# A change to a kernel

A Trainium2 kernel in Tile. Each change is traced through the code before it is run; then its result is given, and at the end why.

## The inputs

The reference program's inputs, by name, type and shape:

~~~text
x: float32 [6250, 256]
src: int32 [100000]
dst: int32 [100000]
L0_gnn_Wq: float32 [256, 256]
L0_gnn_bq: float32 [256]
L0_gnn_Wk: float32 [256, 256]
L0_gnn_bk: float32 [256]
L0_gnn_Wv: float32 [256, 256]
L0_gnn_bv: float32 [256]
L0_gnn_Wo: float32 [256, 256]
L0_gnn_bo: float32 [256]
L0_gnn_W1: float32 [256, 512]
L0_gnn_b1: float32 [512]
L0_gnn_W2: float32 [512, 256]
L0_gnn_b2: float32 [256]
L0_gnn_bn1_g: float32 [256]
L0_gnn_bn1_b: float32 [256]
L0_gnn_bn2_g: float32 [256]
L0_gnn_bn2_b: float32 [256]
L1_gnn_w1: float32 [256, 512]
L1_gnn_b1: float32 [512]
L1_gnn_eps1: float32 []
L1_gnn_w2: float32 [512, 512]
L1_gnn_b2: float32 [512]
L1_gnn_eps2: float32 []
L1_gnn_w3: float32 [512, 256]
L1_gnn_b3: float32 [256]
L1_gnn_eps3: float32 []
~~~

## The kernel

This version passes the check below. Parts that the changes do not touch are left out, as marked.

~~~python
import math
from contextlib import ExitStack
from functools import partial
from types import SimpleNamespace
import concourse.bass as bass
import concourse.tile as tile
from concourse import mybir
from concourse._compat import with_exitstack
FT = mybir.dt.float32
BF = mybir.dt.bfloat16
I32 = mybir.dt.int32
AF = mybir.ActivationFunctionType
OP = mybir.AluOpType
AX = mybir.AxisListType
EN = mybir.EngineType
PSUM = bass.MemoryType.PSUM
DRAM = bass.MemoryType.DRAM
P = 128
NN = 6250
NE = 100000
D = 256
H = 8
C = D // H
BIG = 3.0e38
FB = 125
NFB = 50
# ... lines 27 to 32 stand in the diff
W0 = D + H
SPLIT = 112
DONE = [118 * c - 48 for c in range(NCK)]
PLAN = """
product4:2 s_e:1 flip:1 hot_b0:1 total2:3 add0:2 scan:1 apart0:1 own_v:3 back:1 into_h0:4 add1:2
top:1 lasts:0 att0:3 top0:1 add2:2 top1:1 add3:2 att1:3 top2:1 top3:1 into_h1:4 most:1 statistics:5
store_h:4 add4:2 by_tile:1 add5:2 none:1 largest:1 add6:2 with_own:1 plus_own:1 exponent:1 add7:2
product8:2 apart1:0 turn:3 node0:1 own_w0:1 hot_t0:1 add8:2 node1:1 product12:2 add9:2 node2:1
turned:3 node3:1 own_w1:1 own_s:0 at:1 hot0:0 add10:2 hot1:0 add11:2 add12:2 gathered0:1 add13:2
gathered1:1 add14:2 weight0:1 hot_t1:0 weight1:1 project0:3 weight2:1 weight3:1 project1:3 own_w2:1 exp_ps:1
total0:2 project2:3 total1:2 exp_g:1 product0:1 own_w3:1 project3:3 hot_b1:0
"""
NB = 49
NP = NB * P
LAST = NN - (NB - 1) * P
NT = 784
NEP = NT * P
PADKEY = NP
EP, ER = 112, 7
NCH = 16
UPC = 52
NU = NCH * UPC
NUK = 7
SLOTS = UPC * P
CLAMPED = "block numbers are clamped to the last block on the chip"
GROUPS = [range(g, min(g + 7, NB)) for g in range(0, NB, 7)]
@with_exitstack
def gnn_kernel(ctx: ExitStack, tc: tile.TileContext, a: dict, out: bass.AP):
    nc = tc.nc
    ctx.enter_context(nc.allow_non_contiguous_dma(reason="small loads of columns"))
    const = ctx.enter_context(tc.tile_pool(name="const", bufs=1))
    dram = ctx.enter_context(tc.tile_pool(name="dram", bufs=1, space=DRAM))
    iota = const.tile([P, P], FT, name="iota")
    nc.gpsimd.iota(iota, pattern=[[1, P]], base=0, channel_multiplier=0, allow_small_or_imprecise_dtypes=True)
    iota_p = const.tile([P, 1], FT, name="iota_p")
    nc.gpsimd.iota(iota_p, pattern=[[0, 1]], base=0, channel_multiplier=1, allow_small_or_imprecise_dtypes=True)
    ident = const.tile([P, P], FT, name="ident")
    nc.vector.tensor_scalar(ident, iota, iota_p, None, op0=OP.is_equal)
    ones = const.tile([P, P], FT, name="ones")
    nc.vector.memset(ones, 1.0)
    eps = const.tile([P, 1], FT, name="eps")
    nc.vector.memset(eps, 1e-5)
    def row(pool, name, ap, n):
        t = pool.tile([P, n], FT, name=name)
        nc.sync.dma_start(t, bass.AP(tensor=ap.tensor, offset=ap.offset, ap=[[0, P], [1, n]]))
        return t
    def column(pool, name, ap, n):
        t = pool.tile([P, n], FT, name=name)
        nc.sync.dma_start(t, ap.rearrange("(f p) -> p f", p=P))
        return t
    def weight(pool, name, aps):
        k = aps[0].shape[0] // P
        n = sum(ap.shape[1] for ap in aps)
        t = pool.tile([P, k, n], FT, name=name)
        at = 0
        for ap in aps:
            nc.scalar.dma_start(t[:, :, at : at + ap.shape[1]], ap.rearrange("(k p) n -> p k n", p=P))
            at += ap.shape[1]
        return t
    def halves(engine, to, of):
        for s in (slice(0, SPLIT), slice(SPLIT, FB)):
            engine.dma_start(to(s), of(s))
    def rows_of(ap, b, n=1):
        return ap[b * FB : (b + n) * FB, :].rearrange("(b p) d -> p b d", p=FB)
    def rsqrt(pool, name, var, n, rows=P):
        t = pool.tile([P, n], FT, name=name)
        nc.scalar.activation(t[:rows], var, AF.Sqrt, bias=eps[:rows])
        nc.vector.reciprocal(t[:rows], t[:rows])
        return t
    def layernorm(pool, xs, n):
        mv = pool.tile([P, n, 2], FT, name="ln_mv")
        for k in range(n):
            st = pool.tile([P, 6], FT, name="ln_st")
            nc.vector.bn_stats(st[:FB], xs[k])
            nc.vector.bn_aggr(mv[:FB, k, :], st[:FB])
        r = rsqrt(pool, "ln_r", mv[:FB, :, 1], n, FB)
        m = pool.tile([P, n], FT, name="ln_m")
        nc.vector.scalar_tensor_tensor(m[:FB], mv[:FB, :, 0], -1.0, r[:FB], op0=OP.mult, op1=OP.mult)
        return r, m
    src_t = const.tile([P, NUK * P], I32, name="src_t")
    loc_t = const.tile([P, NUK * P], FT, name="loc_t")
    fst_t = const.tile([P, NUK * P], FT, name="fst_t")
    nodes = const.tile([1, 56], I32, name="nodes")
    def by_chunk(t):
        return t[:, : NCK * CK].rearrange("p (c j) -> p c j", c=NCK)
    src_c, loc_c, lst_c = by_chunk(src_t), by_chunk(loc_t), by_chunk(fst_t)
    loc_d = dram.tile([NCK, CE], BF, name="loc_d")
    fst_d = dram.tile([NCK, CK, P], FT, name="fst_d")
    h_d = dram.tile([P, 2, NN], FT, name="h_d")
    vs_d = dram.tile([NN, W0], FT, name="vs_d")
    x1_d = dram.tile([NN, D], FT, name="x1_d")
    g0_d = dram.tile([NN, D], FT, name="g0_d")
    z_d = dram.tile([NN, 2 * D], FT, name="z_d")
    y_d = dram.tile([NN, D], FT, name="y_d")
    idx = tc.tile_pool(name="idx", bufs=1)
    cp = idx.__enter__()
    idx_ps = tc.tile_pool(name="idx_ps", bufs=1, space=PSUM)
    cps = idx_ps.__enter__()
    def edges(ap, at, rows, n, step=STEP):
        return bass.AP(tensor=ap.tensor, offset=ap.offset + at, ap=[[step, rows], [1, n]])
    def each(ap, at):
        return bass.AP(tensor=ap.tensor, offset=ap.offset + at, ap=[[STEP, 1], [STEP, NCK - 2]])
    def by_two(engine, to, of):
        for s in (slice(0, 48), slice(48, NCK)):
            engine.dma_start(to[s], of[s])
    src, dst = a["src"], a["dst"]
    srow = cp.tile([NCK, CE], I32, name="srow")
    nc.vector.memset(srow[:, :BACK], 0)
    krow = cp.tile([NCK, CE + 2], I32, name="krow")
    nc.vector.memset(krow[:, : BACK + 1], -1)
    nc.vector.memset(krow[:, CE + 1 :], PADKEY)
    at_n = cp.tile([NCK, 1], I32, name="at_n")
    nc.vector.memset(at_n, NN - LASTW)
    for c0, c1 in ((1, 49), (49, NCK - 1)):
        at, n = c0 * STEP, c1 - c0
        nc.scalar.dma_start(srow[c0:c1, :], edges(src, at - BACK, n, CE))
        nc.sync.dma_start(krow[c0:c1, :], edges(dst, at - BACK - 1, n, CE + 2))
        nc.sync.dma_start(at_n[c0:c1, :], edges(dst, at, n, 1))
    nc.scalar.dma_start(srow[0:1, BACK:], edges(src, 0, 1, CE - BACK))
    nc.sync.dma_start(krow[0:1, BACK + 1 :], edges(dst, 0, 1, CE + 1 - BACK))
    nc.scalar.dma_start(srow[NCK - 1 :, :], edges(src, NE - CE, 1, CE))
    nc.sync.dma_start(krow[NCK - 1 :, : CE + 1], edges(dst, NE - CE - 1, 1, CE + 1))
    nc.vector.memset(at_n[0:1, :], 0)
    nc.vector.memset(nodes[:, 0:1], 0)
    nc.vector.memset(nodes[:, NCK - 1 : NCK], NN - LASTW)
    nc.vector.memset(nodes[:, NCK:], NN)
    nc.sync.dma_start(nodes[:, 1 : NCK - 1], each(dst, STEP))
    ahead = cp.tile([1, NCK], I32, name="ahead")
    nc.vector.memset(ahead[:, 0:1], -1)
    nc.sync.dma_start(ahead[:, 1 : NCK - 1], each(dst, STEP - BACK - 1))
    nc.sync.dma_start(ahead[:, NCK - 1 :], edges(dst, NE - CE - 1, 1, 1))
    stop = cp.tile([1, 1], I32, name="stop")
    nc.sync.dma_start(stop, edges(dst, STEP * (NCK - 1), 1, 1))
    line = cp.tile([125, 801], I32, name="line")
# ... lines 167 to 181 left out
    lst = cp.tile([NCK, CK, P], FT, name="lst")
# ... lines 183 to 186 left out
    fst = cp.tile([NCK, CK, P], FT, name="fst")
# ... lines 188 to 192 left out
    for of, to in ((sf, src_c), (loc, loc_c), (lst.rearrange("c j e -> c (j e)"), lst_c)):
        for j0, j1 in ((0, 8), (8, CK)):
# ... lines 195 to 204 left out
    nc.vector.tensor_copy(nodes_f, nodes[:, : NCK + 1])
# ... lines 206 to 217 left out
    nc.vector.tensor_scalar(
        bad[:, 3 * NCK : 3 * NCK + 1], bad[:, 3 * NCK : 3 * NCK + 1], float(NN - LASTW), None, op0=OP.is_lt
    )
    nc.vector.tensor_scalar(
        bad[:, 3 * NCK + 1 :], nodes_f[:, NCK - 2 : NCK - 1], float(NN - P), None, op0=OP.is_gt
# ... lines 223 to 228 left out
    odd_i = cp.tile([1, 1], I32, name="odd_i")
    nc.vector.tensor_copy(odd_i, nodd)
    with (
        tc.tile_pool(name="s0w", bufs=1) as wp,
        tc.tile_pool(name="s0", bufs=2) as sp,
        tc.tile_pool(name="s0_ps", bufs=2, space=PSUM) as pp,
    ):
# ... lines 236 to 238 left out
        for k, name in enumerate(("L0_gnn_bq", "L0_gnn_bk")):
            ap = a[name]
            nc.sync.dma_start(
                b_qk[:, k * D : (k + 1) * D], bass.AP(tensor=ap.tensor, offset=ap.offset, ap=[[0, P], [1, D]])
# ... lines 243 to 276 left out
    flag = nc.values_load(
        odd_i[0:1, 0:1], min_val=0, max_val=NEP, skip_runtime_bounds_check_because="a count of edges and chunks"
# ... lines 279 to 281 left out
    t = SimpleNamespace(**{k: v for k, v in locals().items() if k not in ("t", "ctx")})
# ... lines 283 to 287 left out
def chunked(ctx, tc, a, out, t):
# ... lines 289 to 292 left out
    vs_d, x1_d, g0_d, z_d, y_d = t.vs_d, t.x1_d, t.g0_d, t.z_d, t.y_d
    sizes = [P] * (NCK - 1) + [LASTW]
    def first_nodes():
        got = {}
        def of(c, engine):
            if c in (0, NCK - 1):
                return 0 if c == 0 else NN - LASTW
            if c % 8 == 0 or c == 1:
                c0, c1 = c // 8 * 8, min(c // 8 * 8 + 8, NCK)
                if (engine, c) not in got:
                    _, regs = nc.values_load_multi_w_load_instructions(
                        t.nodes[0:1, c0:c1],
                        engines=[engine],
                        min_val=0,
                        max_val=NN - P,
                        skip_runtime_bounds_check_because="chunks whose rows go past the end take the general path",
                    )
                    got[engine, c] = True
                    got[engine] = regs
            return got[engine][c % 8]
        return of
    def ds(node, c):
        return bass.ds(node, sizes[c])
    def gather(to, table, c, j):
        nc.gpsimd.indirect_dma_start(
            out=to,
            out_offset=None,
            in_=table,
            in_offset=bass.IndirectOffsetOnAxis(ap=src_c[:, c, j : j + 1], axis=0),
        )
# ... lines 323 to 327 left out
    def one_hot(pool, rule, c, **more):
        hot = pool.tile([P, CK, P], FT, name="hot", **more)
        nc.vector.tensor_tensor(
            hot,
            rule[:, None, :P].to_broadcast([P, CK, P]),
            loc_c[:, c, :][:, :, None].to_broadcast([P, CK, P]),
# ... lines 334 to 338 left out
    def by_head(ap):
        return bass.AP(tensor=ap.tensor, offset=ap.offset, ap=[[P, CK], [0, H], [1, P]])
# ... lines 341 to 343 left out
    wp = l0.__enter__()
    h_t = wp.tile([P, 2, NN], FT, name="h_t")
# ... lines 346 to 351 left out
    parts = [(c0, min(512, NN - c0)) for c0 in range(0, NN, 512)]
    stats1 = wp.tile([P, 2, len(parts), 6], FT, name="stats1")
    stats2 = wp.tile([P, 2, len(parts), 6], FT, name="stats2")
    with (
        tc.tile_pool(name="att", bufs=2) as ap,
        tc.tile_pool(name="att_ps", bufs=2, space=PSUM) as pp,
        tc.tile_pool(name="att_rule", bufs=1, space=PSUM) as rp,
    ):
        rule, spare = ruler(rp)
        at_n = spare[:, : CK * 2 * H].rearrange("p (j h) -> p j h", j=CK)
# ... lines 362 to 365 left out
        halves_of = (slice(0, 8), slice(8, CK))
        steps = {}
        def step(f):
            steps[f.__name__] = f
            return f
        def substep(name, f):
            steps[name] = f
        def load(c):
            s = SimpleNamespace(c=c, rows=sizes[c], R=slice(0, sizes[c]))
            s.g = ap.tile([P, CK, W0], FT, name="g", bufs=4)
            for j in range(CK):
                gather(s.g[:, j, :], vs_d, c, j)
            s.fst = ap.tile([CK * H, P], FT, name="fst", bufs=3)
            nc.sync.dma_start(s.fst, by_head(t.fst_d[c]))
            node = first(c, EN.SP)
            s.own = ap.tile([P, W0], FT, name="own", bufs=5)
            nc.sync.dma_start(s.own[s.R], vs_d[ds(node, c), :])
            s.h_own = ap.tile([P, 2, P], FT, name="h_own", bufs=6)
            nc.sync.dma_start(s.h_own[:, :, s.R], t.h_d[:, :, ds(node, c)])
            s.loc_r = ap.tile([P, CE], BF, name="loc_r")
            nc.sync.dma_start(s.loc_r, t.loc_d[c : c + 1, :].to_broadcast([P, CE]))
            s.hot = ap.tile([P, CK, P], FT, name="hot", bufs=3)
            s.hot_b = ap.tile([P, CK, P], BF, name="hot_b")
            s.hot_t = ap.tile([P, CE], BF, name="hot_t")
            s.top = ap.tile([P, CK, H + 1], FT, name="top", bufs=3)
# ... lines 391 to 414 left out
        @step
        def s_e(s):
            s.s_e = ap.tile([P, CK, H], FT, name="s_e")
            nc.scalar.copy(s.s_e, s.g[:, :, D:])
        @step
        def flip(s):
            s.flip = pp.tile([P, P + CK * H], FT, name="flip", bufs=1)
            nc.tensor.transpose(s.flip[: CK * H, :P], s.s_e.rearrange("p j h -> p (j h)"), ident)
        @step
        def scan(s):
            s.up = ap.tile([CK * H, P], FT, name="up")
            nc.vector.tensor_tensor_scan(s.up, s.fst, s.flip[: CK * H, :P], -BIG, OP.add, OP.max)
        @step
        def back(s):
            nc.tensor.transpose(s.flip[:, P:], s.up, ident[: CK * H, : CK * H])
        @step
        def lasts(s):
            nc.scalar.copy(s.top[:, :, H], lst_c[:, s.c, :])
        @step
        def top(s):
            nc.vector.tensor_tensor(
                s.top[:, :, :H],
                s.flip[:, P:].rearrange("p (j h) -> p j h", h=H),
                lst_c[:, s.c, :][:, :, None].to_broadcast([P, CK, H]),
                op=OP.mult,
            )
            s.top3 = ap.tile([P, CK, 3, H + 1], BF, name="top3")
# ... lines 442 to 451 left out
        @step
        def most(s):
            s.most = pp.tile([P, CK, 3, H + 1], FT, name="most", bufs=1)
            for j in range(CK):
# ... lines 456 to 462 left out
        @step
        def own_s(s):
            nc.scalar.copy(s.node[s.R, 0, :], s.own[s.R, D:])
        @step
        def by_tile(s):
# ... lines 468 to 470 left out
            s.by_tile = ap.tile([P, CK, H], FT, name="by_tile")
# ... lines 472 to 474 left out
        @step
        def none(s):
            nc.vector.tensor_tensor(
                s.by_tile[s.R],
                s.by_tile[s.R],
                s.most[s.R, :, 1, H][:, :, None].to_broadcast([s.rows, CK, H]),
                op=OP.add,
            )
        @step
# ... lines 484 to 486 left out
        @step
        def with_own(s):
            nc.vector.tensor_tensor(s.top_s, s.top_s, s.own[s.R, D:], op=OP.max)
        @step
        def plus_own(s):
            nc.vector.tensor_tensor(s.top_s, s.top_s, s.own[s.R, D:], op=OP.add)
        @step
# ... lines 494 to 496 left out
        @step
# ... lines 498 to 500 left out
        @step
        def own_w1(s):
            leaky(s.w_own[s.R])
        @step
        def own_w2(s):
            nc.vector.tensor_tensor(s.w_own[s.R], s.w_own[s.R], s.top_s, op=OP.subtract)
        @step
        def own_w3(s):
            nc.scalar.activation(s.w_own[s.R], s.w_own[s.R], AF.Exp)
        @step
        def at(s):
            s.at_ps = pp.tile([P, 2, 512], FT, name="at_ps", bufs=1)
            s.at_e = s.at_ps[:, :, : 48 * H].rearrange("p q (j k h) -> p q j k h", j=8, k=3)
            for j in range(CK):
# ... lines 515 to 529 left out
        @step
        def weight0(s):
            nc.vector.tensor_tensor(s.s_e, s.s_e, at_n[:, :, :H], op=OP.add)
        @step
        def weight1(s):
            leaky(s.s_e)
        @step
        def weight2(s):
            nc.vector.tensor_tensor(s.s_e, s.s_e, at_n[:, :, H:], op=OP.subtract)
        @step
        def weight3(s):
            nc.vector.tensor_scalar(s.s_e, s.s_e, 0.0, None, op0=OP.min)
        @step
        def exp_ps(s):
            s.w_e = s.at_e[:, :, :, 0, :H]
            for q, js in enumerate(halves_of):
                nc.scalar.activation(s.w_e[:, q, : js.stop - js.start], s.s_e[:, js, :], AF.Exp)
        @step
        def exp_g(s):
            nc.scalar.activation(s.g[:, :, D:], s.s_e, AF.Exp)
        def product(s, j0):
            n = min(4, CK - j0)
# ... lines 552 to 558 left out
        def add_up(s, j):
            if j == 0:
                s.acc = pp.tile([P, W0], FT, name="acc")
            nc.tensor.matmul(s.acc, s.hot[:, j, :], s.g[:, j, :], start=j == 0, stop=j == CK - 1)
        for k in range(2):
            substep(f"gathered{k}", partial(gathered, q=k))
        for k in range(0, CK, 4):
            substep(f"product{k}", partial(product, j0=k))
        for k in range(CK):
            substep(f"add{k}", partial(add_up, j=k))
        @step
# ... lines 570 to 572 left out
        @step
        def total1(s):
            nc.vector.reciprocal(s.total[s.R], s.total[s.R])
        @step
# ... lines 577 to 580 left out
        @step
# ... lines 582 to 584 left out
        @step
# ... lines 586 to 588 left out
        @step
        def att1(s):
            nc.vector.tensor_tensor(s.att[s.R], s.att[s.R], s.own[s.R, :D], op=OP.add)
        @step
# ... lines 593 to 596 left out
        @step
# ... lines 598 to 620 left out
        @step
        def store_h(s):
            nc.scalar.copy(h_t[:, :, ds(first(s.c, EN.Activation), s.c)], s.h_own[:, :, s.R])
        @step
        def statistics(s):
            done = NN if s.c == NCK - 1 else DONE[s.c + 1]
            while todo and sum(parts[todo[0]]) <= done:
                n = todo.pop(0)
# ... lines 629 to 631 left out
        plan = [(name, int(lag)) for name, _, lag in (w.partition(":") for w in PLAN.split())]
        assert len(plan) == len(steps) and {name for name, _ in plan} == set(steps)
        chunks = [load(0), load(1)]
        with tc.manual_schedule(engines={EN.PE, EN.DVE, EN.Activation}):
            for k in range(NCK + max(lag for _, lag in plan)):
                if 0 < k < NCK - 1:
                    chunks.append(load(k + 1))
                for name, lag in plan:
                    if 0 <= k - lag < NCK:
                        steps[name](chunks[k - lag])
    def batchnorm(name, stats):
        g = column(wp, name + "_g", a[f"L0_gnn_{name}_g"], 2)
        b = column(wp, name + "_b", a[f"L0_gnn_{name}_b"], 2)
        mv = wp.tile([P, 2, 2], FT, name=name + "_mv")
        for f in range(2):
            nc.vector.bn_aggr(mv[:, f, :], stats[:, f].rearrange("p c k -> p (c k)"))
        r = t.rsqrt(wp, name + "_r", mv[:, :, 1], 2)
        nc.vector.tensor_tensor(r, r, g, op=OP.mult)
        m = wp.tile([P, 2], FT, name=name + "_m")
        nc.vector.tensor_tensor(m, mv[:, :, 0], r, op=OP.mult)
        nc.vector.tensor_tensor(m, b, m, op=OP.subtract)
        return r, m
    r1, m1 = batchnorm("bn1", stats1)
    with tc.tile_pool(name="s1b", bufs=2) as sp, tc.tile_pool(name="s1b_ps", bufs=4, space=PSUM) as pp:
        for n, (c0, w) in enumerate(parts):
            for f in range(2):
                to = h_t[:, f, c0 : c0 + w]
                nc.vector.tensor_scalar(to, to, r1[:, f : f + 1], m1[:, f : f + 1], op0=OP.mult, op1=OP.add)
            hid = sp.tile([P, 4, 512], FT, name="hid")
            for f in range(4):
                ps = pp.tile([P, 512], FT, name="ps")
                for k in range(2):
                    nc.tensor.matmul(
                        ps[:, :w],
                        w_1[:, k, f * P : (f + 1) * P],
                        h_t[:, k, c0 : c0 + w],
                        start=k == 0,
                        stop=k == 1,
                    )
                nc.scalar.activation(hid[:, f, :w], ps[:, :w], AF.Relu, bias=b_1[:, f : f + 1])
            for f in range(2):
                ps = pp.tile([P, 512], FT, name="ps2")
                for k in range(4):
                    nc.tensor.matmul(
                        ps[:, :w], w_2[:, k, f * P : (f + 1) * P], hid[:, k, :w], start=k == 0, stop=k == 3
                    )
                to = h_t[:, f, c0 : c0 + w]
                nc.vector.scalar_tensor_tensor(to, ps[:, :w], b_2[:, f : f + 1], to, op0=OP.add, op1=OP.add)
                nc.vector.bn_stats(stats2[:, f, n, :], to)
    r2, m2 = batchnorm("bn2", stats2)
    with tc.tile_pool(name="s1c", bufs=2) as sp, tc.tile_pool(name="s1c_ps", bufs=4, space=PSUM) as pp:
        for b0 in range(0, NFB, 5):
            xg = sp.tile([P, 5, D], FT, name="xg", bufs=3)
            halves(nc.sync, lambda s: xg[s], lambda s: rows_of(a["x"], b0, 5)[s])
            for k in range(5):
                b = b0 + k
                hn = sp.tile([P, 2, FB], FT, name="hn")
                tp = pp.tile([P, D], FT, name="tp")
                for f in range(2):
                    nc.scalar.activation(
                        hn[:, f, :],
                        h_t[:, f, b * FB : (b + 1) * FB],
                        AF.Identity,
                        bias=m2[:, f : f + 1],
                        scale=r2[:, f : f + 1],
                    )
                    nc.tensor.transpose(tp[:FB, f * P : (f + 1) * P], hn[:, f, :], ident)
                nc.vector.tensor_tensor(xg[:FB, k, :], xg[:FB, k, :], tp[:FB, :], op=OP.add)
            r, m = t.layernorm(sp, [xg[:FB, k, :] for k in range(5)], 5)
            halves(nc.sync, lambda s: rows_of(x1_d, b0, 5)[s], lambda s: xg[s])
            g0 = sp.tile([P, 5, D], FT, name="g0")
            for k in range(5):
                nc.scalar.activation(
                    g0[:FB, k, :], xg[:FB, k, :], AF.Relu, bias=m[:FB, k : k + 1], scale=r[:FB, k : k + 1]
                )
            halves(nc.scalar, lambda s: rows_of(g0_d, b0, 5)[s], lambda s: g0[s])
    l0.__exit__(None, None, None)
    wp = ctx.enter_context(tc.tile_pool(name="l1w", bufs=1))
    eps1 = wp.tile([P, 3], FT, name="eps1")
    for k in range(3):
        ap = a[f"L1_gnn_eps{k + 1}"]
        nc.sync.dma_start(eps1[:, k : k + 1], bass.AP(tensor=ap.tensor, offset=ap.offset, ap=[[0, P], [1, 1]]))
    nc.vector.tensor_scalar(eps1, eps1, 1.0, None, op0=OP.add)
    g_w1 = weight(wp, "g_w1", [a["L1_gnn_w1"]])
    g_w2 = weight(wp, "g_w2", [a["L1_gnn_w2"]])
    g_w3 = weight(wp, "g_w3", [a["L1_gnn_w3"]])
    g_b1 = column(wp, "g_b1", a["L1_gnn_b1"], 4)
    g_b2 = row(wp, "g_b2", a["L1_gnn_b2"], 2 * D)
    g_b3 = row(wp, "g_b3", a["L1_gnn_b3"], D)
    rule = ruler(ctx.enter_context(tc.tile_pool(name="l1_rule", bufs=1, space=PSUM)))[0]
# ... lines 722 to 735 stand in the diff
            if j in between and work:
                work.pop(0)()
        return ps
    def own_rows(pool, table, c, n, node):
        t = pool.tile([P, n], FT, name="own", bufs=3)
        nc.sync.dma_start(t[: sizes[c]], table[ds(node, c), :])
        return t
    def flip_of(sp, pp, c, own, to):
        R = slice(0, sizes[c])
        def flip():
            n = to.shape[1]
            tp = pp.tile([P, n, P], FT, name="tp")
            for f in range(n):
# ... lines 749 to 756 stand in the diff
            g1 = sp.tile([P, 4, 4 * P], FT, name="g1")
            tt_f = tt.rearrange("p f q n -> p f (q n)")
            def one(f):
                h_ps = pp.tile([P, 4 * P], FT, name="h_ps")
                for k in range(2):
                    nc.tensor.matmul(
                        h_ps[:, :n], g_w1[:, k, f * P : (f + 1) * P], tt_f[:, k, :n], start=k == 0, stop=k == 1
                    )
                nc.scalar.activation(g1[:, f, :n], h_ps[:, :n], AF.Relu, bias=g_b1[:, f : f + 1])
            def two(q):
                c, node = cs[q], nodes[q]
                R = slice(0, sizes[c])
                z_ps = pp.tile([P, 2 * D], FT, name="z_ps", bufs=1)
                for k in range(4):
                    nc.tensor.matmul(
                        z_ps[R], g1[:, k, q * P : q * P + sizes[c]], g_w2[:, k, :], start=k == 0, stop=k == 3
                    )
                z = sp.tile([P, 2 * D], FT, name="z")
                nc.vector.tensor_copy(z[R], z_ps[R])
                nc.sync.dma_start(z_d[ds(node, c), :], z[R])
            return [partial(one, f) for f in range(4)] + [partial(two, q) for q in range(len(cs))]
        for c0 in range(0, NCK, 4):
            cs = list(range(c0, min(c0 + 4, NCK)))
            tt = sp.tile([P, 2, 4, P], FT, name="tt")
            nodes = []
            for q, c in enumerate(cs):
# ... lines 783 to 796 stand in the diff
            def three():
                y_ps = pp.tile([P, D], FT, name="y_ps", bufs=1)
                for k in range(4):
                    nc.tensor.matmul(y_ps[R], tt[:, k, R], g_w3[:, k, :], start=k == 0, stop=k == 3)
                y = sp.tile([P, D], FT, name="y")
                nc.scalar.copy(y[R], y_ps[R])
                nc.sync.dma_start(y_d[ds(node, c), :], y[R])
                x1 = sp.tile([P, D], FT, name="x1")
                nc.sync.dma_start(x1[R], x1_d[ds(node, c), :])
                nc.vector.tensor_tensor(x1[R], x1[R], g_b3[R], op=OP.add)
                nc.vector.scalar_tensor_tensor(
                    base[R, c, :], y[R], eps1[R, 2:3], x1[R], op0=OP.mult, op1=OP.add
                )
            return three
        for c in range(NCK):
# ... lines 812 to 818 stand in the diff
            tt = sp.tile([P, 4, P], FT, name="tt")
# ... lines 820 to 830 stand in the diff
@with_exitstack
def general(ctx, tc, a, out, t):
    nc = tc.nc
    iota, iota_p, ident, ones, eps = t.iota, t.iota_p, t.ident, t.ones, t.eps
    row, column, weight = t.row, t.column, t.weight
    dram = t.dram
    src_a, dst_a = edge_lists(tc, dram, a)
    counting_sort(tc, dram, src_a, dst_a, iota, iota_p, ident)
    def flat(ap):
        return ap.rearrange("(p j) o -> p (j o)", p=EP)
    const = ctx.enter_context(tc.tile_pool(name="gconst", bufs=1))
    src_t, loc_t, fst_t = t.src_t, t.loc_t, t.fst_t
    blk_r = const.tile([1, NUK * P], I32, name="blk_r")
    blk_j = const.tile([1, UPC, NCH], I32, name="blk_j")
    loc_u = dram.tile([NUK * P, P], FT, name="loc_u")
    fst_u = dram.tile([NUK * P, P], FT, name="fst_u")
    edges = dram.tile([NT, 3 * P], FT, name="edges")
    with (
        tc.tile_pool(name="unit", bufs=1) as up,
        tc.tile_pool(name="unit2", bufs=2) as up2,
        tc.tile_pool(name="unit_ps", bufs=1, space=PSUM) as ups,
    ):
        si = up.tile([EP, ER * P], I32, name="si")
        nc.sync.dma_start(si, flat(src_a[0:NEP, :]))
        ki = up.tile([EP, ER * P], I32, name="ki")
        nc.scalar.dma_start(ki, flat(dst_a[1 : NEP + 1, :]))
        pi = up.tile([EP, ER * P], I32, name="pi")
        nc.sync.dma_start(pi, flat(dst_a[0:NEP, :]))
        eg = up.tile([EP, ER, 3, P], FT, name="eg")
        def tiles(t):
            return t.rearrange("p (r e) -> p r e", r=ER)
        nc.vector.tensor_copy(eg[:, :, 0, :], tiles(si))
        nc.vector.tensor_copy(eg[:, :, 1, :], tiles(ki))
        nc.vector.tensor_tensor(eg[:, :, 2, :], tiles(ki), tiles(pi), op=OP.not_equal)
        nc.sync.dma_start(edges.rearrange("(p r) k -> p r k", p=EP), eg.rearrange("p r k e -> p r (k e)"))
        kf = up.tile([EP, ER * P], FT, name="kf")
        nc.vector.tensor_copy(kf, ki)
        cnt = up.tile([P, NB], FT, name="cnt")
        nc.vector.memset(cnt, 0.0)
        junk = up.tile([EP, ER * P], FT, name="junk")
        for b in range(1, NB):
            nc.vector.tensor_scalar(
                junk, kf, float(b * P), None, op0=OP.is_lt, op1=OP.add, accum_out=cnt[:EP, b : b + 1]
            )
        begin_ps = ups.tile([P, NB], FT, name="begin_ps")
        nc.tensor.matmul(begin_ps, ones, cnt, start=True, stop=True)
        begin = up.tile([P, NB + 1], FT, name="begin")
        nc.vector.tensor_copy(begin[:, :NB], begin_ps)
        nc.vector.memset(begin[:, NB:], float(NE))
        lo_i = up.tile([P, NB + 1], I32, name="lo_i")
        nc.vector.tensor_copy(lo_i, begin)
        hi_i = up.tile([P, NB + 1], I32, name="hi_i")
        nc.vector.tensor_scalar(hi_i, begin, float(P - 1), None, op0=OP.add)
        nc.vector.tensor_scalar(lo_i, lo_i, 7, None, op0=OP.arith_shift_right)
        nc.vector.tensor_scalar(hi_i, hi_i, 7, None, op0=OP.arith_shift_right)
        lo = up.tile([P, NB], FT, name="lo")
        nc.vector.tensor_copy(lo, lo_i[:, :NB])
        hi = up.tile([P, NB], FT, name="hi")
        nc.vector.tensor_copy(hi, hi_i[:, 1:])
        some = up.tile([P, NB], FT, name="some")
        nc.vector.tensor_tensor(some, begin[:, 1:], begin[:, :NB], op=OP.is_gt)
        num = up.tile([P, NB], FT, name="num")
        nc.vector.tensor_tensor(num, hi, lo, op=OP.subtract)
        nc.vector.tensor_tensor(num, num, some, op=OP.mult)
        zero = up.tile([P, NB], FT, name="zero")
        nc.vector.memset(zero, 0.0)
        uend = up.tile([P, NB], FT, name="uend")
        nc.vector.tensor_tensor_scan(uend, num, zero, 0.0, OP.add, OP.add)
        shift = up.tile([P, NB], FT, name="shift")
        nc.vector.tensor_tensor(shift, lo, uend, op=OP.subtract)
        nc.vector.tensor_tensor(shift, shift, num, op=OP.add)
        u_col = up.tile([P, NUK], FT, name="u_col")
        nc.gpsimd.iota(
            u_col, pattern=[[P, NUK]], base=0, channel_multiplier=1, allow_small_or_imprecise_dtypes=True
        )
        sel = up.tile([P, NUK, NB], FT, name="sel")
        u_b = u_col[:, :, None].to_broadcast([P, NUK, NB])
        nc.vector.tensor_tensor(sel, uend[:, None, :].to_broadcast([P, NUK, NB]), u_b, op=OP.is_le)
        blk = up.tile([P, NUK], FT, name="blk")
        nc.vector.tensor_reduce(blk, sel, AX.X, OP.add)
# ... lines 911 to 924 left out
        til_i = up.tile([P, NUK], I32, name="til_i")
# ... lines 926 to 928 left out
        nc.vector.tensor_scalar(off, blk, float(P), None, op0=OP.mult)
        for k in range(NUK):
            g = up2.tile([P, 3, P], FT, name="eg_u")
            nc.gpsimd.indirect_dma_start(
# ... lines 933 to 935 left out
                in_offset=bass.IndirectOffsetOnAxis(ap=til_i[:, k : k + 1], axis=0),
# ... lines 937 to 951 left out
    def load_blocks(engine, ap):
        _, got = nc.values_load_multi_w_load_instructions(
            ap, engines=[engine], min_val=0, max_val=NB - 1, skip_runtime_bounds_check_because=CLAMPED
# ... lines 955 to 984 left out
    g0_d = dram.tile([NP, D], FT, name="g0_d")
    g1_d = dram.tile([NP, 2 * D], FT, name="g1_d")
    y_d = dram.tile([NP, D], FT, name="y_d")
# ... lines 988 to 991 left out
    with (
        tc.tile_pool(name="s0w", bufs=1) as wp,
        tc.tile_pool(name="s0", bufs=2) as sp,
        tc.tile_pool(name="s0_ps", bufs=2, space=PSUM) as pp,
    ):
# ... lines 997 to 999 left out
        for k, name in enumerate(("L0_gnn_bq", "L0_gnn_bk")):
            ap = a[name]
            nc.sync.dma_start(
                b_qk[:, k * D : (k + 1) * D], bass.AP(tensor=ap.tensor, offset=ap.offset, ap=[[0, P], [1, D]])
            )
        b_v = row(wp, "b_v", a["L0_gnn_bv"], D)
        for group in GROUPS:
# ... lines 1007 to 1009 left out
            for k, i in enumerate(group):
# ... lines 1011 to 1035 left out
    with tc.tile_pool(name="p0", bufs=1) as p0, tc.tile_pool(name="p0_ps", bufs=2, space=PSUM) as pp:
# ... lines 1037 to 1041 left out
        with tc.tile_pool(name="p0g", bufs=2) as gp:
            for j4 in range(UPC // 4):
                src_ps = pp.tile([P, 4, P], FT, name="src_ps")
                dst_ps = pp.tile([P, 4, P], FT, name="dst_ps")
                for q in range(4):
                    j = j4 * 4 + q
                    sg = gp.tile([P, NCH, H], FT, name="sg", bufs=3)
                    for c in range(NCH):
                        u = c * UPC + j
                        nc.gpsimd.indirect_dma_start(
# ... lines 1052 to 1054 left out
                            in_offset=bass.IndirectOffsetOnAxis(ap=src_t[:, u : u + 1], axis=0),
# ... lines 1056 to 1058 left out
                    for half in range(2):
                        c8 = half * 8
                        hot = gp.tile([P, 8, P], FT, name="hot")
                        nc.sync.dma_start(hot, loc_rows[j : j + 1, c8 : c8 + 8, :].to_broadcast([P, 8, P]))
                        nc.vector.tensor_scalar(hot, hot, iota_p, None, op0=OP.is_equal)
                        blocks = load_blocks(EN.PE, blk_j[0:1, j, c8 : c8 + 8])
                        for c in range(8):
                            nc.tensor.matmul(
                                ed_ps[:, c8 + c, :],
                                hot[:, c, :],
                                s_sb[:, bass.ds(blocks[c], 1), :].rearrange("p o h -> p (o h)"),
# ... lines 1070 to 1079 left out
        for back in (False, True):
            for c in range(NCH):
                at = fst_u.rearrange("u e -> (u e)")[c * SLOTS + back : (c + 1) * SLOTS + back]
                (nc.sync, nc.scalar)[c % 2].dma_start(
                    aux[c * H : (c + 1) * H, :], at.rearrange("(o n) -> o n", o=1).to_broadcast([H, SLOTS])
# ... lines 1085 to 1117 left out
    def aggregate(table, acc, n, width, weights=None):
        with (
            tc.tile_pool(name="agg", bufs=3) as gp,
            tc.tile_pool(name="agg_ps", bufs=4, space=PSUM) as pp,
        ):
            for u in range(NU):
                if u % 8 == 0:
                    blocks = load_blocks(EN.DVE, blk_r[0:1, u : u + 8])
                g = gp.tile([P, n], FT, name="g", bufs=6)
                nc.gpsimd.indirect_dma_start(
                    out=g,
                    out_offset=None,
                    in_=table,
                    in_offset=bass.IndirectOffsetOnAxis(ap=src_t[:, u : u + 1], axis=0),
                )
                hot = gp.tile([P, P], FT, name="hot")
                nc.vector.tensor_scalar(hot, iota, loc_t[:, u : u + 1], None, op0=OP.is_equal)
                if weights is not None:
# ... lines 1136 to 1144 left out
                ps = pp.tile([P, width], FT, name="ps")
                nc.tensor.matmul(ps, hot, g, start=True, stop=True)
                into = acc[:, bass.ds(blocks[u % 8], 1), :width].rearrange("p o d -> p (o d)")
                nc.vector.tensor_tensor(into, into, ps, op=OP.add)
# ... lines 1149 to 1155 left out
    wp = l0w.__enter__()
# ... lines 1157 to 1162 left out
    chunks = [(c0, min(512, NN - c0)) for c0 in range(0, NN, 512)]
    def blocks_of(c0, w):
        return [(i, i * P - c0, min(P, NN - i * P)) for i in range(c0 // P, -(-(c0 + w) // P))]
# ... lines 1166 to 1179 left out
    with tc.tile_pool(name="s1a", bufs=3) as sp, tc.tile_pool(name="s1a_ps", bufs=2, space=PSUM) as pp:
# ... lines 1181 to 1189 left out
        for n, (c0, w) in enumerate(chunks):
            att_t = sp.tile([P, 2, 512], FT, name="att_t", bufs=2)
            for i, at, rows in blocks_of(c0, w):
# ... lines 1193 to 1211 left out
                nc.scalar.copy(att_t[:, :, at : at + rows], tp[:, :, :rows])
            for f in range(2):
                ps = pp.tile([P, 512], FT, name="ps")
                for k in range(2):
                    nc.tensor.matmul(
                        ps[:, :w], w_o[:, k, f * P : (f + 1) * P], att_t[:, k, :w], start=k == 0, stop=k == 1
                    )
                to = h_t[:, f, c0 : c0 + w]
                nc.vector.scalar_tensor_tensor(to, ps[:, :w], b_o[:, f : f + 1], to, op0=OP.add, op1=OP.add)
# ... lines 1221 to 1225 left out
    for k in range(3):
        ap = a[f"L1_gnn_eps{k + 1}"]
        nc.sync.dma_start(eps1[:, k : k + 1], bass.AP(tensor=ap.tensor, offset=ap.offset, ap=[[0, P], [1, 1]]))
    nc.vector.tensor_scalar(eps1, eps1, 1.0, None, op0=OP.add)
    r1, m1 = batchnorm("bn1", stats1)
    with tc.tile_pool(name="s1b", bufs=2) as sp, tc.tile_pool(name="s1b_ps", bufs=3, space=PSUM) as pp:
        for n, (c0, w) in enumerate(chunks):
# ... lines 1233 to 1236 left out
            for f in range(4):
                ps = pp.tile([P, 512], FT, name="ps")
                for k in range(2):
                    nc.tensor.matmul(
                        ps[:, :w],
# ... lines 1242 to 1246 left out
                nc.scalar.activation(hid[:, f, :w], ps[:, :w], AF.Relu, bias=b_1[:, f : f + 1])
            for f in range(2):
                ps = pp.tile([P, 512], FT, name="ps2")
                for k in range(4):
                    nc.tensor.matmul(
                        ps[:, :w], w_2[:, k, f * P : (f + 1) * P], hid[:, k, :w], start=k == 0, stop=k == 3
                    )
                to = h_t[:, f, c0 : c0 + w]
                nc.vector.scalar_tensor_tensor(to, ps[:, :w], b_2[:, f : f + 1], to, op0=OP.add, op1=OP.add)
                nc.vector.bn_stats(stats2[:, f, n, :], to)
    r2, m2 = batchnorm("bn2", stats2)
    with tc.tile_pool(name="s1c", bufs=2) as sp, tc.tile_pool(name="s1c_ps", bufs=3, space=PSUM) as pp:
        for group in GROUPS:
            xg = sp.tile([P, 7, D], FT, name="xg")
            load_x(xg, group)
            for k, i in enumerate(group):
                rows = min(P, NN - i * P)
# ... lines 1264 to 1277 left out
            for k, i in enumerate(group):
# ... lines 1279 to 1281 left out
                nc.scalar.dma_start(g0_d[i * P : (i + 1) * P, :], g0)
    l0w.__exit__(None, None, None)
    l0.__exit__(None, None, None)
    wp = ctx.enter_context(tc.tile_pool(name="l1w", bufs=1))
# ... lines 1286 to 1291 left out
    aggregate(g0_d, acc, D, D)
    with tc.tile_pool(name="s2", bufs=3) as sp, tc.tile_pool(name="s2_ps", bufs=3, space=PSUM) as pp:
        for i in range(NB):
# ... lines 1295 to 1299 left out
            ps = pp.tile([P, 2 * D], FT, name="ps")
            for f in range(2):
                nc.tensor.matmul(ps, tt[:, f, :], g_w1[:, f, :], start=f == 0, stop=f == 1)
            g1 = sp.tile([P, 2 * D], FT, name="g1")
            nc.vector.tensor_tensor(g1, ps, g_b1, op=OP.add)
# ... lines 1305 to 1308 left out
    with tc.tile_pool(name="s3", bufs=2) as sp, tc.tile_pool(name="s3_ps", bufs=2, space=PSUM) as pp:
        for b0 in range(0, NB, 4):
# ... lines 1311 to 1318 left out
            for f in range(4):
                ps = pp.tile([P, 4, P], FT, name="ps")
                for k in range(4):
                    nc.tensor.matmul(
                        ps[:, :nb, :],
# ... lines 1324 to 1328 left out
                nc.scalar.activation(g2[:, f, :nb, :], ps[:, :nb, :], AF.Relu, bias=g_b2[:, f : f + 1])
            for q in range(nb):
# ... lines 1331 to 1336 left out
                nc.sync.dma_start(y_d[i * P : (i + 1) * P, :], y)
# ... lines 1338 to 1343 left out
    aggregate(y_d, acc, D, D)
    for n, group in enumerate(GROUPS):
# ... lines 1346 to 1351 left out
def segment_scan(tc, pool, psum, ident):
    nc = tc.nc
    def carry_in(starts, last, back):
# ... lines 1355 to 1359 left out
        tp = psum.tile([1, 2, P], FT, name="ed_ps")
# ... lines 1361 to 1381 left out
        cp = psum.tile([P, 1], FT, name="ed_ps")
# ... lines 1383 to 1387 left out
def edge_lists(tc, dram, a):
    nc = tc.nc
    src_a = dram.tile([NEP, 1], I32, name="src_a")
    dst_a = dram.tile([NEP + 1, 1], I32, name="dst_a")
    with tc.tile_pool(name="lists", bufs=1) as sp:
        npad = NEP - NE
        padk = sp.tile([1, npad], I32, name="padk")
        nc.vector.memset(padk, PADKEY)
        pads = sp.tile([1, npad], I32, name="pads")
        nc.vector.memset(pads, 0)
        before = sp.tile([1, 1], I32, name="before")
        nc.vector.memset(before, -1)
        keys, srcs = dst_a[1 : NE + 1, :], src_a[0:NE, :]
        nc.scalar.dma_start(keys.rearrange("(p j) o -> p (j o)", p=16), a["dst"].rearrange("(p j) -> p j", p=16))
        nc.sync.dma_start(srcs.rearrange("(p j) o -> p (j o)", p=16), a["src"].rearrange("(p j) -> p j", p=16))
        nc.sync.dma_start(dst_a[NE + 1 :, :].rearrange("(p j) o -> p (j o)", p=1), padk)
        nc.sync.dma_start(dst_a[0:1, :], before)
        nc.scalar.dma_start(src_a[NE:, :].rearrange("(p j) o -> p (j o)", p=1), pads)
    return src_a, dst_a
def counting_sort(tc, dram, src_a, dst_a, iota, iota_p, ident):
    nc = tc.nc
    NK = NB + 1
    src_b = dram.tile([NEP, 1], I32, name="src_b")
    dst_b = dram.tile([NEP, 1], I32, name="dst_b")
    with (
        tc.tile_pool(name="sort1", bufs=1) as sp,
        tc.tile_pool(name="sort_ps", bufs=1, space=PSUM) as pp,
    ):
# ... lines 1416 to 1421 left out
        def one_hot(k):
            part = sp.tile([P, 2], I32, name="part")
# ... lines 1424 to 1432 left out
        def add_counts(high, low):
            ps = pp.tile([NK, P], FT, name="count_ps")
            nc.tensor.matmul(ps, high, low, start=True, stop=True)
            nc.vector.tensor_tensor(count, count, ps, op=OP.add)
        keys = dst_a[1 : NEP + 1, :]
        with tc.For_i(0, NEP, P) as at:
            k = sp.tile([P, 1], I32, name="k")
            nc.sync.dma_start(k, keys[bass.ds(at, P), :])
# ... lines 1441 to 1452 left out
        with tc.For_i(0, NEP, P) as at:
            k = sp.tile([P, 1], I32, name="k")
            nc.sync.dma_start(k, keys[bass.ds(at, P), :])
            s = sp.tile([P, 1], I32, name="s")
            nc.scalar.dma_start(s, src_a[bass.ds(at, P), :])
# ... lines 1458 to 1462 left out
            same = sp.tile([P, P], FT, name="same")
# ... lines 1464 to 1476 left out
            pos_i = sp.tile([P, 1], I32, name="pos_i")
            nc.vector.tensor_copy(pos_i, pos)
            for t, to in ((s, src_b), (k, dst_b)):
                nc.gpsimd.indirect_dma_start(
                    out=to,
                    out_offset=bass.IndirectOffsetOnAxis(ap=pos_i, axis=0),
# ... lines 1483 to 1492 left out
_INS = ["x", "src", "dst"]
# ... lines 1494 to 1496 left out
def kernel(**inputs):
# ... lines 1498 to 1508 left out
    out = nc.dram_tensor("out_0_dram", (NN, D), FT, kind="ExternalOutput").ap()
# ... lines 1510 to 1513 left out
~~~

## The check

Each version is built for the chip and then run in the instruction-level simulator with its race detector on. The run must end, and the outputs must be finite and agree with the reference within bounds. A version can fail by a data race, a semaphore race, a deadlock, NaN or inf, wrong values, a read of memory that it has not written, or a refusal by the build. The simulator fills memory that was never written with NaN and refuses most reads of bytes that still belong to an earlier tile. Tile gives a tile its slot at its first write; tiles of one tag take their slots in the order in which the code first writes them, while other ready work may be reordered; a deadlock over slots is found when the kernel is built.

## Change 1, to the kernel above

~~~diff
--- before.py
+++ after.py
@@ -27,6 +27,7 @@
 NCK = 53
 CK = 15
 CE = CK * P
+FAR = {EN.Activation: range(3, NCK - 1, 4), EN.SP: range(5, NCK - 1, 4)}
 STEP = 1891
 BACK = 29
 LASTW = 112
@@ -722,14 +723,56 @@
     hots = []
     between = (2, 4, 5, 6, 7, 8, 10, 11, 12, 13)
     base = wp.tile([P, NCK, D], FT, name="base")
-    def neighbours(pool, psum, table, c, n, bufs, hots, work):
+    far_src = {}
+    for engine, cs in FAR.items():
+        t_src = wp.tile([1, len(cs), P], I32, name="far_src")
+        ap = a["src"]
+        nc.sync.dma_start(
+            t_src,
+            bass.AP(
+                tensor=ap.tensor,
+                offset=ap.offset + cs[0] * STEP - BACK + (CK - 1) * P,
+                ap=[[NE, 1], [STEP * cs.step, len(cs)], [1, P]],
+            ),
+        )
+        far_src[engine] = t_src
+    def far_rows(engine, pool, table, n):
+        done = {}
+        queue = {EN.Activation: nc.scalar, EN.SP: nc.sync}[engine]
+        def steps():
+            for k, c in enumerate(FAR[engine]):
+                while c - 4 > at[0]:
+                    yield
+                t_rows = pool.tile([P, n], FT, name="far")
+                done[c] = t_rows
+                for e in range(P):
+                    if e % 8 == 0:
+                        _, regs = nc.values_load_multi_w_load_instructions(
+                            far_src[engine][0:1, k, e : e + 8],
+                            engines=[engine],
+                            min_val=0,
+                            max_val=NN - 1,
+                            skip_runtime_bounds_check_because="sources are nodes",
+                            bass_reorder=False,
+                        )
+                    queue.dma_start(t_rows[e : e + 1, :], table[bass.ds(regs[e % 8], 1), :])
+                    yield
+        at = [-1]
+        return done, at, steps()
+    def neighbours(pool, psum, table, c, n, bufs, hots, work, far):
         if c == 0:
             hots.append(one_hot(pool, rule, 0))
         hot = hots.pop()
         ps = psum.tile([P, n], FT, name="sum")
         for j in range(CK):
-            g = pool.tile([P, n], FT, name="g", bufs=bufs)
-            gather(g, table, c, j)
+            for done, at, steps in far:
+                at[0] = c
+                for _ in range(2 if j % 3 else 3):
+                    next(steps, None)
+            g = next((done.pop(c) for done, _, _ in far if j == CK - 1 and c in done), None)
+            if g is None:
+                g = pool.tile([P, n], FT, name="g", bufs=bufs)
+                gather(g, table, c, j)
             nc.tensor.matmul(ps, hot[:, j, :], g, start=j == 0, stop=j == CK - 1)
             if j == 9 and c + 1 < NCK:
                 hots.append(one_hot(pool, rule, c + 1))
@@ -749,8 +792,13 @@
                 nc.tensor.transpose(tp[:, f, R], own[R, f * P : (f + 1) * P], ident[R, R])
             nc.scalar.copy(to[:, :, R], tp[:, :, R])
         return flip
-    with tc.tile_pool(name="s2", bufs=2) as sp, tc.tile_pool(name="s2_ps", bufs=2, space=PSUM) as pp:
+    with (
+        tc.tile_pool(name="s2", bufs=2) as sp,
+        tc.tile_pool(name="s2_ps", bufs=2, space=PSUM) as pp,
+        tc.manual_schedule(engines=set(FAR)),
+    ):
         first = first_nodes()
+        far = [far_rows(engine, sp, g0_d, D) for engine in FAR]
         work = []
         def layer12(cs, tt, nodes):
             n = sum(sizes[c] for c in cs)
@@ -783,14 +831,19 @@
                 R = slice(0, sizes[c])
                 nodes.append(first(c, EN.SP))
                 own = own_rows(sp, g0_d, c, D, nodes[q])
-                ps = neighbours(sp, pp, g0_d, c, D, 40, hots, work)
+                ps = neighbours(sp, pp, g0_d, c, D, 40, hots, work, far)
                 nc.vector.scalar_tensor_tensor(own[R], own[R], eps1[R, 0:1], ps[R], op0=OP.mult, op1=OP.add)
                 work.append(flip_of(sp, pp, c, own, tt[:, :, q]))
             work += layer12(cs, tt, nodes)
         for f in work:
             f()
-    with tc.tile_pool(name="s3", bufs=2) as sp, tc.tile_pool(name="s3_ps", bufs=2, space=PSUM) as pp:
+    with (
+        tc.tile_pool(name="s3", bufs=2) as sp,
+        tc.tile_pool(name="s3_ps", bufs=2, space=PSUM) as pp,
+        tc.manual_schedule(engines=set(FAR)),
+    ):
         first = first_nodes()
+        far = [far_rows(engine, sp, z_d, 2 * D) for engine in FAR]
         work = []
         def layer3(c, tt, node):
             R = slice(0, sizes[c])
@@ -812,7 +865,7 @@
             R = slice(0, sizes[c])
             node = first(c, EN.SP)
             own = own_rows(sp, z_d, c, 2 * D, node)
-            ps = neighbours(sp, pp, z_d, c, 2 * D, 24, hots, work)
+            ps = neighbours(sp, pp, z_d, c, 2 * D, 24, hots, work, far)
             nc.vector.scalar_tensor_tensor(own[R], own[R], eps1[R, 1:2], ps[R], op0=OP.mult, op1=OP.add)
             nc.vector.tensor_tensor(own[R], own[R], g_b2[R], op=OP.add)
             nc.scalar.activation(own[R], own[R], AF.Relu)
@@ -820,11 +873,16 @@
             work += [flip_of(sp, pp, c, own, tt), layer3(c, tt, node)]
         for f in work:
             f()
-    with tc.tile_pool(name="s4", bufs=2) as sp, tc.tile_pool(name="s4_ps", bufs=2, space=PSUM) as pp:
+    with (
+        tc.tile_pool(name="s4", bufs=2) as sp,
+        tc.tile_pool(name="s4_ps", bufs=2, space=PSUM) as pp,
+        tc.manual_schedule(engines=set(FAR)),
+    ):
         first = first_nodes()
+        far = [far_rows(engine, sp, y_d, D) for engine in FAR]
         for c in range(NCK):
             R = slice(0, sizes[c])
-            ps = neighbours(sp, pp, y_d, c, D, 40, hots, [])
+            ps = neighbours(sp, pp, y_d, c, D, 40, hots, [], far)
             o = sp.tile([P, D], FT, name="o", bufs=3)
             nc.vector.tensor_tensor(o[R], ps[R], base[R, c, :], op=OP.add)
             nc.sync.dma_start(out[ds(first(c, EN.SP), c), :], o[R])
~~~

### Trace

1. The diff in order.
- `FAR` gives chunks 3, 7, ..., 51 to Activation and 5, 9, ..., 49 to SP.
- `far_src` has two tiles `t_src`, `[1, len(cs), P]` I32, in `wp` (pool `l1w`, `bufs=1`), both `name="far_src"`, loaded from `a["src"]` through `nc.sync`.
- `far_rows` is a generator that fills `[P, n]` tiles `far` row by row, with eight registers per load.
- `neighbours` steps the generators and takes the far tile for j=14, else gathers.
- s2, s3 and s4 get `tc.manual_schedule(engines=set(FAR))`, a `far` list over `g0_d`, `z_d` and `y_d`, and the extra argument.

2. Chunk lists. `range(3, 52, 4)` is 3, 7, ..., 51, 13 chunks. `range(5, 52, 4)` is 5, 9, ..., 49, 12 chunks. Chunks 0 and 52, which have other start rules, are in neither list.

3. Source addresses. For c=3 the offset is 3*1891 - 29 + 14*128 = 7436. The ordinary chunk load starts at `at - BACK`, and tile 14 adds 1792, so the edges are the same. The step is 4*1891 = 7564 per k. For c=51 the last element is 51*1891 - 29 + 1792 + 127 = 98331, below 100000. The first dimension has count 1, so its step NE is never taken. Row e takes the source of edge e, which matches the partition that `gather` fills. The addresses close.

4. Are 128 rows emitted before the matmul of j=14? A chunk has five j with j%3 equal to 0, three steps each, and ten with two: 15 + 20 = 35 steps. Activation starts tile 3 at c=0 because 3-4 = -1 is not above 0. It has 105 rows after c=2 and reaches 128 within c=3. It then starts tile 7 at once (7-4 = 3 is not above 3) and emits 12 rows of it in c=3. Through c=6 that makes 117, and 11 more come in c=7. Tile 11 gets 24 rows in c=7 and is full in c=10. From c=11 on each tile starts at j=0 of chunk c-4 and has up to 140 steps before chunk c even begins. SP starts tile 5 at c=1 and fills it within c=4. Tile 51 starts at c=47 and fills in c=50. No unwritten row reaches a matmul.

5. Slots of tag `far`, two of them, shared by both engines. First writes come in the order 3, 5, 7, 9, 11. Tile 7 is first written in c=3 before the j=14 matmul that reads tile 3 is traced. Could that close a ring? The Activation DMA then waits for that matmul. The matmul needs rows of tile 3 already issued, the `hot` made on DVE in c=2, earlier gathers, and the `sum` slot freed by DVE after chunk 1. None lies behind the blocked DMA. PE is not among the manual engines, so transposes whose output waits for a later Activation copy need not stand in front of it. Tile 9 on SP at c=5, j=0 waits for the j=14 matmul of chunk 5. `own` of chunk 5 was issued before it, and no operand of the matmul comes from a later SP instruction. This costs time, but no ring is visible here.

6. Operands of the row copies. `t_rows[e : e + 1, :]` is one partition and the source is one DRAM row, both FT, on SP and Activation queues. The Trainium skill's DMA page makes dtype casts a thing those queues cannot do, and there is none. Rows land in disjoint partitions. The writes of `g0_d`, `z_d` and `y_d` are tracked through their DRAM tiles, so a dynamic row waits for them. Index bounds 0 to 6249 hold for node numbers.

7. Space. The two source lists are 13*512 = 6656 and 12*512 = 6144 bytes per partition if both were resident. The `far` tiles add 2 KiB in s2 and s4 and 4 KiB in s3. Growth is small.

8. Now `far_src` itself. The loop runs `t_src = wp.tile([1, len(cs), P], I32, name="far_src")` twice. Does each engine get its own slot? The pool is `l1w` with `bufs=1`. Tiles of one tag share `bufs` slots, and no `tag` is given. Helpers such as `row` create every tile from the variable `t` in one-buffer pools under differing `name` values, and those tiles live together (`g_b2`, `g_b3`), so the name decides the tag. Here both the name and the variable are identical on both trips. So the Activation list (13 chunks) and the SP list (12 chunks) share one slot sized to the larger.

9. Lifetimes. The Activation list is written first, and the dictionary keeps it. Its readers are the `values_load_multi_w_load_instructions` calls on Activation in s2, s3 and s4, the last for c=51, e=120 in s4. The release of a tile depends on all its accessors. The SP list is first written by the second `nc.sync.dma_start(t_src, ...)`, before s2, and must wait for that release.

10. Can the release come without the SP list? SP's first load of its list in s2, c=1, reads `far_src[EN.SP][0:1, 0, 0:8]`, so it waits for the second DMA. The rows of tile 5 wait for it, and the j=14 matmul of chunk 5 in s2 waits for those rows. `z_d` of chunk 5 follows from that sum, and s3's far rows and gathers read `z_d`. s4's Activation row DMAs read `y_d`, computed from s3. Activation is in manual order, so the final list reads in s4 stand behind those row DMAs. The ring is: second list DMA, Activation's last read in s4, `y_d`, `z_d`, sum of chunk 5 in s2, SP rows, second list DMA. Every edge is fixed, and no reordering of other work removes one.

11. Does something break earlier? The slot is not overwritten early, because the allocator holds the write back; hence no stale read or race arises. The differing shapes are allowed, as a slot takes the maximum size. Register pressure on SP grows by eight live values, and the printed lines give no limit for it.

12. Weighing. The single `far_src` slot is certain on every schedule and appears when slots are assigned in the build. The shared `far` tag is at most a lesser risk. The forecast is a deadlock over the slot of `far_src`, reported while building.

Verdict before the run: it deadlocks (chance of passing: 4 in 100).

### Result

The version deadlocked.

~~~text
DeadlockException: Deadlock detected!
Tile far_src_63974 (needed by I-63975, InstDMACopy from kernel.py::730) is waiting for a slot of tag 'far_src' (without tag= or offset=, a tile's tag is its name) of pool 'l1w' (bufs=1); all of that tag's slots are held by far_src_63972.
Tile hot_65343 (needed by I-65344, InstTensorTensor from kernel.py::331) is waiting for a slot of tag 'hot' (without tag= or offset=, a tile's tag is its name) of pool 's2' (bufs=2); all of that tag's slots are held by hot_64722, hot_65031.
Tile sum_65132 (needed by I-65143, InstMatmult from kernel.py::776) is waiting for a slot of tag 'sum' (without tag= or offset=, a tile's tag is its name) of pool 's2_ps' (bufs=2); all of that tag's slots are held by sum_64517, sum_64825.
Tile g_65967 (needed by I-65970, InstDMACopy from kernel.py::318) is waiting for a slot of tag 'g' (without tag= or offset=, a tile's tag is its name) of pool 's2' (bufs=40); all of that tag's slots are held by g_65139, g_65165, g_65174, g_65206, g_65215, g_65245, g_65277, g_65290, g_65320, g_65338, g_65347, g_65362, g_65395, g_65410, g_65417, g_65467, g_65476, g_65485, g_65534, g_65543, g_65552, g_65580, g_65606, g_65615, g_65626, g_65671, g_65680, g_65691, g_65717, g_65754, g_65763, g_65806, g_65821, g_65830, g_65856, g_65884, g_65893, g_65902, g_65947, g_65958.
If the tiles on a line above must be live at the same time, raise bufs= for their tag or give some of them another tag.
  line 1568, in kernel: with tile.TileContext(nc) as tc:
~~~

## Trying a fix

Steps 8 to 10 already found this. The message's `far_src_63972` is the Activation list, holding the only `far_src` slot of `l1w`; `far_src_63974` is the SP list waiting for it. The `hot`, `sum` and `g` lines are the resulting pile-up. Each list needs its own tag.

~~~diff
--- before.py
+++ after.py
@@ -726,5 +726,5 @@
     far_src = {}
     for engine, cs in FAR.items():
-        t_src = wp.tile([1, len(cs), P], I32, name="far_src")
+        t_src = wp.tile([1, len(cs), P], I32, name=f"far_src{cs[0]}")
         ap = a["src"]
         nc.sync.dma_start(
~~~

The names become `far_src3` and `far_src5`, so both lists stay resident and the second load waits for no reader. This adds 6144 bytes per partition; the printed tiles of s2 and `l1w` appear to leave room for it. The two shared `far` slots now come into play: tile 7 waits for the last matmul of chunk 3, tile 9 for that of chunk 5, and neither matmul needs anything behind the blocked queue. Register limits stay unseen, so some risk remains. Chance of passing: 77 in 100.

The patched version passed the check.

The pass confirms that one tag per list ends the deadlock, and that the shared `far` tag with its two slots passes this check. It gives no register or space total, and the patched version was not run on a chip. The patch cures the fault and takes back no part of the change; it gives up 6144 bytes per partition. A `tag=` per engine, or two buffers for that tag, would serve too.

## Why change 1 failed

The deciding rule is the message's: without `tag=` or `offset=`, a tile's tag is its name. Tiles of one tag share `bufs` slots, and a slot comes back only after its tile's last access. Two lists that must be live together, in a pool opened with `bufs=1`, therefore need two tags, or two buffers for the tag they share. The kernel before the change had no such lists, and the printed calls of its helpers on `l1w` give each lasting tile a name of its own.

On a chip. The build stops while the instructions are being ordered, so no program exists and nothing reaches a chip.

The trace in hindsight. The forecast was right, by the real cause. Step 8 decided it, and steps 9 and 10 closed the ring; these steps hold.

The message settles step 8's inference that the name decides the tag.

Step 5 left the shared `far` tag as a lesser risk without a ring. The patched version keeps that tag shared and passes, so step 5's reading is borne out for this check. Step 11 on registers rested on an unprinted limit; the patched version keeps the same register loads and passes. Step 6 assumed the tracking of dynamic DRAM rows, and the pass does not speak against it.

To carry over. When a change creates tiles in a loop and keeps them in a dictionary, compare the number kept live with `bufs` for the tag that their name gives. Then follow the first tile's last reader, and ask whether it depends on the tile still waiting.
